# A change to a kernel

A Trainium2 kernel in raw Bass. Each change is traced through the code before it is run; then its result is given, and at the end why.

## The inputs

From the reference program:

~~~python
kernel_name = 'mk_seq_postln_d1_jaxref_r4_c38f5d'
~~~

The reference program's inputs, by name, type and shape:

~~~text
L0_attn_q: float32 [8, 1024, 256]
L0_attn_in_proj_weight: float32 [768, 256]
L0_attn_in_proj_bias: float32 [768]
L0_attn_out_w: float32 [256, 256]
L0_attn_out_b: float32 [256]
L0_attn_rel_pe: float32 [129, 16]
L0_ffn_w1: float32 [1024, 256]
L0_ffn_b1: float32 [1024]
L0_ffn_w2: float32 [256, 1024]
L0_ffn_b2: float32 [256]
~~~

## The kernel

This version passes the check below. Parts that the changes do not touch are left out, as marked.

~~~python
from contextlib import ExitStack
import concourse.bass as bass
from concourse import mybir
F32 = mybir.dt.float32
F32R = mybir.dt.float32r
ALU = mybir.AluOpType
ACT = mybir.ActivationFunctionType
AX_X = mybir.AxisListType.X
P = 128
TERM_Q = (0, 0, 1)
TERM_K = (1, 0, 0)
TERMS = len(TERM_Q)
PARTS = 2
def flat(ap, offset, dims):
    return bass.AP(tensor=ap.tensor, offset=ap.offset + offset, ap=[list(d) for d in dims])
def over(ap, count, at):
    dims = [list(d) for d in ap.ap]
    return bass.AP(tensor=ap.tensor, offset=ap.offset, ap=dims[:at] + [[0, count]] + dims[at:])
def post_ln_block(nc, x, w_in, b_in, w_out, b_out, rel, w1, b1, w2, b2, out):
    B, T, E = x.shape
    R, D = rel.shape
    H = E // D
    HID = w1.shape[0]
    REACH = R // 2
    NT = T // P
    HG = 2
    NG = H // HG
    G = B * NG
    KE = E // P
    KH = HID // P
    VC = D + 1
    HALF = REACH
    ROWS = TERMS * D
    QROWS = ROWS + 2
    ROW_TILE = P // HG
    SLOTS = 4
    RIGHT = NT - 2
    KCOLS = (RIGHT + NT + 1) * P
    EPS = 1e-5
    assert R == P + 1 and QROWS <= ROW_TILE and KE == 2 and T == 1024
    outer = ExitStack()
    with outer:
        def sem_in(ctx, name):
            return ctx.enter_context(nc.semaphore(name))
        def sb_in(ctx, name, shape, dt):
            return ctx.enter_context(nc.sbuf_tensor(name, shape, dt))
        q_scr = nc.dram_tensor("q_scr", [PARTS, G, HG * D, T], F32).ap()
        k_scr = nc.dram_tensor("k_scr", [PARTS, G, HG * D, KCOLS], F32).ap()
        v_scr = nc.dram_tensor("v_scr", [G, P, NT * HG * VC], F32).ap()
        BAND_ROW = 3 * P
        band_scr = nc.dram_tensor("band_scr", [SLOTS * HG * NT * P + 1, BAND_ROW], F32).ap()
        o_scr = nc.dram_tensor("o_scr", [B, H, D + 1, T], F32).ap()
        inverse_scr = nc.dram_tensor("inverse_scr", [B * T // 512, H, 512], F32).ap()
# ... lines 54 to 64 left out
        with ExitStack() as ctx:
            def sb(name, shape, dt):
                return sb_in(ctx, name, shape, dt)
            def sem(name):
                return sem_in(ctx, name)
# ... lines 70 to 78 left out
            bank = [ctx.enter_context(nc.psum_tensor(f"bank{i}", [P, 512], F32)) for i in range(8)]
            with ExitStack() as c0:
# ... lines 81 to 125 left out
                def _(sp):
                    sp.dma_start(w_in_s[:], w_in.rearrange("(j p) e -> p j e", p=P)).then_inc(s_win, 16)
                    sp.dma_start(w1_s[:], w1.rearrange("(j p) e -> p j e", p=P)).then_inc(s_w1, 16)
                    sp.dma_start(w2_s[:], w2.rearrange("(j p) e -> p j e", p=P)).then_inc(s_w, 16)
                    sp.dma_start(w_out_s[:], w_out.rearrange("(j p) e -> p j e", p=P)).then_inc(s_w, 16)
                    sp.wait_ge(s_rel, 2)
                    for h in range(HG):
                        for t in range(TERMS):
                            row = h * ROW_TILE + t * D
                            sp.dma_start(rel_terms[row:row + D, :].bitcast(F32),
                                         rel_parts[:, TERM_K[t], :].bitcast(F32)).then_inc(s_relt, 16)
                    sp.wait_ge(s_relt, 16 * HG * TERMS)
                @block.scalar
                def _(act):
                    def evacuate(n):
                        src, dst = jobs[n]
                        act.wait_ge(s_tr, n + 1)
                        nc.scalar.activation(dst, bank[n % 8][:, 0:len(src) * P], ACT.Copy).then_inc(s_eva, 1)
# ... lines 144 to 149 left out
                    for n, r in enumerate((0, R - 1)):
                        for h in range(P // D):
                            act.dma_start(rel_ends[h * D:(h + 1) * D, n:n + 1],
                                          flat(rel, r * D, [[1, D], [1, 1]]),
                                          allow_slow_non_contiguous=True).then_inc(s_small, 16)
                    act.dma_start(bv_row[:], flat(b_in, 2 * E, [[0, P], [1, E]])).then_inc(s_small, 16)
                    act.dma_start(bo_row[:], flat(b_out, 0, [[0, P], [1, E]])).then_inc(s_small, 16)
                    act.dma_start(b2_row[:], flat(b2, 0, [[0, P], [1, E]])).then_inc(s_small, 16)
                    for n in range(0, 4, 2):
                        src, dst = jobs[n]
# ... lines 160 to 171 left out
                def _(pool):
                    pool.dma_start(x_s[:, 0], x[0].rearrange("(j p) e -> p j e", p=P)).then_inc(s_x[0], 16)
                    nc.gpsimd.memset(zeros[:], 0.0).then_inc(s_set, 1)
                    nc.gpsimd.memset(ident[:], 0.0).then_inc(s_set, 1)
                    nc.gpsimd.memset(eps_col[:], EPS).then_inc(s_set, 1)
                    pool.wait_ge(s_set, 2)
                    nc.gpsimd.affine_select(out=ident[:], in_=ident[:], compare_op=ALU.not_equal, fill=1.0,
                                            base=0, pattern=[[-1, P]], channel_multiplier=1).then_inc(s_set, 1)
                    pool.wait_ge(s_w1, 16)
                    pool.wait_ge(s_w, 32)
                    pool.dma_start(x_s[:, 1], x[1].rearrange("(j p) e -> p j e", p=P)).then_inc(s_x[1], 16)
                @block.vector
                def _(dve):
                    def evacuate(n):
                        src, dst = jobs[n]
                        dve.wait_ge(s_tr, n + 1)
                        nc.vector.tensor_copy(dst, bank[n % 8][:, 0:len(src) * P]).then_inc(s_evd, 1)
# ... lines 189 to 209 left out
                    for j in range(2):
                        nc.vector.tensor_copy(alpha2_wide[:, j, :], over(alpha2[:, j], P, 1)).then_inc(s_src, 1)
                    for n in range(9, len(jobs), 2):
                        evacuate(n)
# ... lines 214 to 218 left out
                def _(pe):
                    pe.wait_ge(s_set, 4)
                    pe.wait_ge(s_win, 16)
                    for n, (src, dst) in enumerate(jobs):
# ... lines 223 to 228 left out
                        if n >= 8:
                            pe.wait_ge(s_evd if n % 2 else s_eva, (n - 8) // 2 + 1)
                        for j, a in enumerate(src):
                            last = nc.tensor.transpose(bank[n % 8][:, j * P:(j + 1) * P], a, ident[:])
# ... lines 233 to 237 left out
            PRODUCTS = 12
            token = sb("token", [P, 2], F32)
            STORES = 2 * PARTS + PARTS + 1
# ... lines 241 to 248 left out
            def key_pieces(half):
                if half == 0:
                    return [(0, HALF, RIGHT * P, bk_right), (HALF, 512, RIGHT * P, bk_left), (2 * P, 512, -2 * P, bk_right)]
                return [(0, 512, RIGHT * P + 512, bk_left), (0, 512, 512 - 2 * P, bk_right)]
            block = ctx.enter_context(nc.Block())
            @block.gpsimd
            def _(pool):
                nc.gpsimd.memset(token[:, 0:1], 0.0).then_inc(s_lo, 8)
                nc.gpsimd.memset(token[:, 1:2], 0.0).then_inc(s_vev, 4)
                nc.gpsimd.memset(v_s[:, 0, :, :, :, D:VC], 1.0).then_inc(s_store[0], 16 * STORES)
                nc.gpsimd.memset(v_s[:, 1, :, :, :, D:VC], 1.0).then_inc(s_store[1], 16 * STORES)
                with pool.Fori(0, B // 2 - 1) as i:
                    for a in range(2):
                        pool.wait_ge(s_turned, i * 8 + (4 * a + 4))
                        pool.dma_start(x_s[:, a], x[i * 2 + (2 + a)].rearrange("(j p) e -> p j e", p=P)).then_inc(s_x[a], 16)
            @block.sync
            def _(sp):
                for a in range(SLOTS * HG):
                    sp.dma_start(flat(band_scr, a * NT * P * BAND_ROW,
                                      [[BAND_ROW, P], [P * BAND_ROW, NT], [1, P]]),
                                 zeros[:]).then_inc(s_zero, 16)
                sp.dma_start(band_scr[SLOTS * HG * NT * P:, 0:P], zeros[0:1, 0]).then_inc(s_zero, 16)
                with sp.Fori(0, B // 2) as i:
                    for a in range(2):
                        b = i * 2 + a
                        def rows_of(scr, c):
                            return scr[c, bass.ds(b * NG, NG)].rearrange("g r t -> (g r) t").rearrange(
                                "(m p) t -> p m t", p=P)
# ... lines 277 to 301 left out
                        def free_bank():
                            if job < 4:
                                pe.wait_ge(s_vev, b * 4 + (job + 1))
                            elif job < 8:
                                pe.wait_ge(s_lo, b * 8 + (job + 1))
                            elif job < 12:
                                pe.wait_ge(s_xev, b * 4 + (job - 7))
                            else:
                                pe.wait_ge(s_lo, b * 8 + (job - 3))
                            return bank[job % 8]
# ... lines 312 to 384 left out
                        def low_part(dst, src, hi, bias):
                            return nc.vector.scalar_tensor_tensor(out=dst, in0=src, scalar=bias, in1=hi.bitcast(F32),
                                                                  op0=ALU.add, op1=ALU.subtract)
# ... lines 388 to 411 left out
        with ExitStack() as ctx:
            def sb(name, shape, dt):
                return sb_in(ctx, name, shape, dt)
            def sem(name):
                return sem_in(ctx, name)
            QT = 4
            UNITS = 2 * NT
            CH = NT
            LOOK_AHEAD = 24
            BAND_AHEAD = 36
            BANDS_OUT = 4
            RING = 3
            LOOPS = (G - 4) // SLOTS
            FIRST, LAST = 1, 1 + LOOPS * SLOTS
            VCOLS = NT * HG * VC
            LOADS = 2 * HG
# ... lines 428 to 434 left out
            band_out = sb("band_out", [P, BANDS_OUT, 2, 2 * P], F32)
# ... lines 436 to 440 left out
            zero = sb("zero", [P, HG, QT], F32)
# ... lines 442 to 445 left out
            weigh_ps = [ctx.enter_context(nc.psum_tensor(f"weigh_ps{a}", [P, HG, 512], F32)) for a in range(2)]
            ring_ps = [ctx.enter_context(nc.psum_tensor(f"ring_ps{a}", [P, 512], F32)) for a in range(RING)]
            sum_ps = ctx.enter_context(nc.psum_tensor("sum_ps", [P, 512], F32))
            s_set = sem("constants_set")
            s_one = sem("ones_in")
            s_q = [sem(f"queries_in{a}") for a in range(SLOTS)]
            s_k = [sem(f"keys_in{a}") for a in range(SLOTS)]
            s_v = [sem(f"values_in{a}") for a in range(SLOTS)]
            s_bp = sem("band_product_ready")
            s_be = sem("band_product_read")
            s_bw = [sem(f"band_written{a}") for a in range(BANDS_OUT)]
            s_b = [sem(f"band_in{j}") for j in range(CH)]
            s_look = sem("look_ready")
            s_seen = sem("look_read")
            s_neg = sem("minus_max_ready")
            s_passed = sem("waits_passed")
            s_mm = sem("minus_max_split")
            s_turn = sem("minus_max_turned")
            s_tc = sem("minus_max_copied")
# ... lines 465 to 470 left out
            def looks_at(step, u):
                return 0 <= step * UNITS + u + LOOK_AHEAD < G * UNITS
            def bands_at(step, u):
                return u % 2 == 0 and 0 <= step * UNITS + u + BAND_AHEAD < G * UNITS
            TURN_AT = {3: 0, 11: 1}
            def turns_at(step, u):
                return u in TURN_AT and 0 <= step + 1 < G
            def look_index(step, u):
                return step * UNITS + u + LOOK_AHEAD
            def chunk_index(step, u):
                return (step * UNITS + u + BAND_AHEAD) // 2
            def turn_index(step, u):
                return 2 * (step + 1) + TURN_AT[u]
            START = -(-BAND_AHEAD // UNITS)
            slot_of, before = {}, {}
            order = []
            for step in range(-START, G):
                for u in range(UNITS):
# ... lines 489 to 492 left out
                    if bands_at(step, u):
                        order.append(("band", chunk_index(step, u)))
            for n, what in enumerate(order):
                slot_of[what] = n % RING
                before[what] = order[n - RING] if n >= RING else None
            def cnt(i, per_step, value):
                return i * (SLOTS * per_step) + value
            def key_tile(n, tile):
                return RIGHT + n if n <= tile + 1 else n - 2
            block = ctx.enter_context(nc.Block())
            def load_queries(eng, i, c):
                for h in range(HG):
                    r0 = h * ROW_TILE
                    part = [q_scr[p, i * SLOTS + c, h * D:(h + 1) * D] for p in range(PARTS)]
                    eng.dma_start(queries[r0:r0 + 2 * D, c % SLOTS].bitcast(F32),
                                  over(part[0], 2, 0)).then_inc(s_q[c % SLOTS], 16)
                    eng.dma_start(queries[r0 + 2 * D:r0 + 3 * D, c % SLOTS].bitcast(F32),
                                  part[1]).then_inc(s_q[c % SLOTS], 16)
            def load_keys(eng, i, c):
                for h in range(HG):
                    r0 = h * ROW_TILE
                    part = [k_scr[p, i * SLOTS + c, h * D:(h + 1) * D] for p in range(PARTS)]
                    eng.dma_start(keys[r0:r0 + D, c % SLOTS].bitcast(F32), part[1]).then_inc(s_k[c % SLOTS], 16)
                    eng.dma_start(keys[r0 + D:r0 + 3 * D, c % SLOTS].bitcast(F32),
                                  over(part[0], 2, 0)).then_inc(s_k[c % SLOTS], 16)
            def load_values(eng, i, c):
                eng.dma_start(values[:, c % SLOTS, 0:VCOLS], v_scr[i * SLOTS + c]).then_inc(s_v[c % SLOTS], 16)
            @block.sync
            def _(sp):
                def band_base(c, j):
                    return ((c % SLOTS * HG + j % HG) * NT + j // HG * 2) * P * BAND_ROW + P
                def write_band(i, step, u):
                    n = chunk_index(step, u)
                    c, j = n // CH, n % CH
                    sp.wait_ge(s_be, cnt(i, CH, n + 1))
                    sp.dma_start(flat(band_scr, band_base(c, j), [[BAND_ROW, P], [P * BAND_ROW, 2], [1, 2 * P]]),
                                 band_out[:, n % BANDS_OUT]).then_inc(s_bw[n % BANDS_OUT], 16)
                def read_band(i, n):
                    c, j = n // CH, n % CH
                    m, h = j // HG, j % HG
                    sp.wait_ge(s_bw[n % BANDS_OUT], cnt(i, 16 * CH // BANDS_OUT, 16 * (n // BANDS_OUT + 1)))
                    def read(e0, e1, c0, c1, offset):
                        sp.dma_start(band[:, c % SLOTS, 2 * m + e0:2 * m + e1, h, c0:c1],
                                     flat(band_scr, band_base(c, j) + e0 * P * BAND_ROW + offset,
                                          [[BAND_ROW - 1, P], [P * BAND_ROW, e1 - e0], [1, c1 - c0]])
                                     ).then_inc(s_b[j], 16)
                    if m == 0:
                        read(0, 1, HALF, 2 * P, HALF)
                        read(1, 2, 0, 2 * P, 0)
                    elif m == NT // 2 - 1:
                        read(0, 1, 0, 2 * P, 0)
                        read(1, 2, 0, P, 0)
                        read(1, 2, P, P + HALF, 2 * P)
                    else:
                        read(0, 2, 0, 2 * P, 0)
                def load_minus_max(i, step, g):
                    c = step + 1
                    sp.wait_ge(s_tc, cnt(i, 2, 2 * c + g + 1))
                    for h in range(HG):
                        r0 = h * ROW_TILE + ROWS
                        rows = queries[r0:r0 + PARTS, c % SLOTS, g * 512:(g + 1) * 512].bitcast(F32)
                        sp.dma_start(rows.rearrange("r (a p) -> r a p", a=QT),
                                     minus_max[h * PARTS * QT:(h + 1) * PARTS * QT, g, :].bitcast(F32)
                                     .rearrange("r (a p) -> r a p", a=1)).then_inc(s_min[g][c % SLOTS], 16)
                o_heads = o_scr.rearrange("b h r t -> (b h) r t")
                def store_sums(i, c):
                    sp.wait_ge(s_ws, cnt(i, 1, c + 1))
                    for h in range(HG):
                        for g in range(2):
                            r0 = (h * 2 + g) * 32
                            sp.dma_start(o_heads[(i * SLOTS + c) * HG + h, :, g * 512:(g + 1) * 512],
                                         weighted_s[r0:r0 + VC, c % 2]).then_inc(s_ho[c % 2], 16)
                def unit(i, step, u):
                    if u == 1 and 0 <= step and step + 3 < G:
                        if step > 0:
                            sp.wait_ge(s_sc, cnt(i, 2 * UNITS, step * 2 * UNITS))
                        load_queries(sp, i, step + 3)
                    if u == 2 and step > 0:
                        store_sums(i, step - 1)
                    if u == 4 and turns_at(step, 3):
                        load_minus_max(i, step, 0)
                    if u == 12 and turns_at(step, 11):
                        load_minus_max(i, step, 1)
                    if bands_at(step, u):
                        write_band(i, step, u)
                    n = chunk_index(step, u) - 2
                    if u % 2 == 0 and 0 <= n < G * CH:
                        read_band(i, n)
                for c in range(3):
                    load_queries(sp, 0, c)
                sp.wait_ge(s_set, 5)
                for h in range(HG):
                    row = keys[h * ROW_TILE + ROWS:h * ROW_TILE + QROWS].bitcast(F32)
                    sp.dma_start(flat(row, 0, [row.ap[0], [P, SLOTS * KCOLS // P], [1, P]]),
                                 flat(ones[:], 0, [ones[:].ap[0], [0, SLOTS * KCOLS // P], [1, P]])
                                 ).then_inc(s_one, 16)
                for step in range(-START, FIRST):
                    for u in range(UNITS):
                        unit(0, step, u)
                with sp.Fori(0, LOOPS) as i:
# ... lines 593 to 602 left out
            def _(pool):
                def minus_maxima(i, step, g):
                    c = step + 1
                    done = cnt(i, 2, 2 * c + g + 1)
                    pool.wait_ge(s_seen, cnt(i, HG * UNITS, HG * (c * UNITS + (g + 1) * NT)))
                    nc.gpsimd.tensor_tensor(negative[:, g], zero[:], row_max[:, g], ALU.subtract)
                    nc.gpsimd.tensor_tensor(negative_parts[:, g, :, 0].bitcast(F32R), zero[:], row_max[:, g],
                                            ALU.subtract).then_inc(s_neg, 1)
                    pool.wait_ge(s_neg, done)
                    nc.gpsimd.tensor_tensor(negative_parts[:, g, :, 1], negative[:, g], negative_parts[:, g, :, 0],
                                            ALU.subtract).then_inc(s_mm, 1)
                def step_of(i, step):
                    if step + 1 < G:
                        minus_maxima(i, step, 0)
                    if 0 <= step and step + 3 < G:
                        if step > 0:
                            pool.wait_ge(s_av, cnt(i, NT, step * NT))
                        load_keys(pool, i, step + 3)
                        load_values(pool, i, step + 3)
                    if step + 1 < G:
                        minus_maxima(i, step, 1)
                nc.gpsimd.memset(no_band, 0.0).then_inc(s_set, 1)
                nc.gpsimd.memset(ones[:], 1.0).then_inc(s_set, 1)
                nc.gpsimd.memset(zero[:], 0.0).then_inc(s_set, 1)
                nc.gpsimd.memset(band[:, :, 0, :, 0:HALF], 0.0).then_inc(s_set, 1)
                nc.gpsimd.memset(band[:, :, NT - 1, :, P + HALF:2 * P], 0.0).then_inc(s_set, 1)
                nc.gpsimd.memset(values[:, :, VCOLS:], 0.0).then_inc(s_set, 1)
                for a in range(2):
                    nc.gpsimd.memset(token[:, a:a + 1], 0.0).then_inc(s_ho[a], 16 * 2 * HG)
                for c in range(3):
                    load_keys(pool, 0, c)
                for c in range(3):
                    load_values(pool, 0, c)
                pool.wait_ge(s_set, 6)
                for step in range(-1, FIRST):
                    step_of(0, step)
                with pool.Fori(0, LOOPS) as i:
                    for k in range(SLOTS):
                        step_of(i, FIRST + k)
                for step in range(LAST, G):
                    step_of(0, step)
            @block.scalar
            def _(act):
                def copy_sums(i, c):
                    act.wait_ge(s_av, cnt(i, NT, (c + 1) * NT))
                    act.wait_ge(s_ho[c % 2], cnt(i, 16 * HG, 16 * 2 * HG * (c // 2 + 1)))
                    nc.scalar.activation(weighted_s[:, c % 2], sum_ps[:], ACT.Copy).then_inc(s_ws, 1)
                def copy_band(i, n):
                    act.wait_ge(s_bp, cnt(i, CH, n + 1))
                    if n >= BANDS_OUT:
                        act.wait_ge(s_bw[n % BANDS_OUT], cnt(i, 16 * CH // BANDS_OUT, 16 * (n // BANDS_OUT)))
                    nc.scalar.activation(band_out[:, n % BANDS_OUT],
                                         ring_ps[slot_of["band", n]][:].rearrange("p (a c) -> p a c", a=2),
                                         ACT.Copy).then_inc(s_be, 1)
                def copy_turned(i, n):
                    act.wait_ge(s_turn, cnt(i, 2, n + 1))
                    nc.scalar.activation(minus_max[:, n % 2, :], ring_ps[slot_of["turn", n]][0:HG * PARTS * QT, 0:P],
                                         ACT.Copy).then_inc(s_tc, 1)
                def unit(i, step, u):
                    if step >= 0:
                        act.wait_ge(s_sc, cnt(i, 2 * UNITS, 2 * (step * UNITS + u + 1)))
                        nc.scalar.activation(probs[:, u % 4], weigh_ps[u % 2][:], ACT.Exp).then_inc(s_pr, 1)
                    if u == 1 and step > 0:
                        copy_sums(i, step - 1)
                    if turns_at(step, u):
                        copy_turned(i, turn_index(step, u))
                    if bands_at(step, u):
                        copy_band(i, chunk_index(step, u))
# ... lines 671 to 682 left out
            def _(dve):
                def look(i, n):
                    c, li = n // UNITS, n % UNITS
                    tile, half = li // 2, li % 2
                    for h in range(HG):
                        src = ring_ps[slot_of["look", HG * n + h]]
                        first = partial_max[:, tile % 2, h:h + 1]
                        dve.wait_ge(s_look, cnt(i, HG * UNITS, HG * n + h + 1))
                        if half == 0:
                            nc.vector.reduce_max(first, src[:], AX_X).then_inc(s_seen, 1)
                            continue
                        j = tile // 2 * HG + h
                        reads = 16 * (2, 1, 1, 3)[tile // 2]
                        dve.wait_ge(s_b[j], cnt(i, reads, (c + 1) * reads))
                        dve.wait_ge(s_seen, cnt(i, HG * UNITS, HG * (n - 1) + h + 1))
                        dve.sem_inc(s_passed, 1)
                        mine = band[:, c % SLOTS, tile, h]
                        bias = flat(no_band, 0, [mine.ap[0], [mine.offset - no_band.offset, 2], [1, 2 * P]])
                        both = src[:].rearrange("p (a c) -> p a c", a=2)
                        nc.vector.tensor_tensor_reduce(
                            out=both, in0=both, in1=bias, scale=1.0, scalar=first, op0=ALU.add, op1=ALU.max,
                            accum_out=row_max[:, tile // QT, h, tile % QT:tile % QT + 1]).then_inc(s_seen, 1)
                def unit(i, step, u):
                    if looks_at(step, u):
                        look(i, look_index(step, u))
                dve.wait_ge(s_set, 5)
                for step in range(-START, FIRST):
                    for u in range(UNITS):
                        unit(0, step, u)
                with dve.Fori(0, LOOPS) as i:
                    for k in range(SLOTS):
                        for u in range(UNITS):
                            unit(i, FIRST + k, u)
                for step in range(LAST, G):
                    for u in range(UNITS):
                        unit(0, step, u)
            @block.tensor
            def _(pe):
                def query_rows(c, h, rows, c0, c1):
                    return queries[h * ROW_TILE:h * ROW_TILE + rows, c % SLOTS, c0:c1]
                def key_rows(c, h, rows, c0, c1):
                    return keys[h * ROW_TILE:h * ROW_TILE + rows, c % SLOTS, c0:c1]
                def ring_bank(i, what):
                    if before[what]:
                        kind, n = before[what]
                        if kind == "look":
                            pe.wait_ge(s_seen, cnt(i, HG * UNITS, n + 1))
                        elif kind == "band":
                            pe.wait_ge(s_be, cnt(i, CH, n + 1))
                        else:
                            pe.wait_ge(s_tc, cnt(i, 2, n + 1))
                    return ring_ps[slot_of[what]]
                def band_product(i, n):
# ... lines 736 to 748 left out
                def look(i, n, h):
                    c, li = n // UNITS, n % UNITS
                    tile, half = li // 2, li % 2
                    if li == 0 and h == 0:
                        pe.wait_ge(s_k[c % SLOTS], i * (16 * LOADS) + 16 * LOADS * (c // SLOTS + 1))
                    dst = ring_bank(i, ("look", HG * n + h))
                    c0 = (tile + half * QT) * P
                    nc.tensor.matmul(dst[:], query_rows(c, h, ROWS, tile * P, (tile + 1) * P),
                                     key_rows(c, h, ROWS, c0, c0 + 512), start=True, stop=True,
                                     tile_position=(h * ROW_TILE, 0)).then_inc(s_look, 1)
                def turn_max(i, n):
                    g = n % 2
                    pe.wait_ge(s_mm, cnt(i, 2, n + 1))
                    dst = ring_bank(i, ("turn", n))
                    nc.tensor.transpose(dst[0:HG * PARTS * QT, 0:P],
                                        negative_parts[:, g].rearrange("p h c t -> p (h c t)"),
                                        ident[:]).then_inc(s_turn, 1)
                def turn_bands(i, c, u):
# ... lines 767 to 769 left out
                    if c * UNITS + u >= 2:
                        pe.wait_ge(s_pr, cnt(i, UNITS, c * UNITS + u - 1))
                    for h in range(HG):
                        first = True
# ... lines 774 to 795 left out
                def weighted(i, c, n):
                    pe.wait_ge(s_pr, cnt(i, UNITS, c * UNITS + 2 * n + 2))
                    if n == 0:
                        pe.wait_ge(s_v[c % SLOTS], i * 16 + 16 * (c // SLOTS + 1))
                        if c > 0:
                            pe.wait_ge(s_ws, cnt(i, 1, c))
                    for h in range(HG):
                        for g in range(2):
                            r0, v0 = (h * 2 + g) * 32, (n * HG + h) * VC
                            last = nc.tensor.matmul(sum_ps[r0:r0 + 32, :], values[:, c % SLOTS, v0:v0 + 32],
                                                    probs[:, (2 * n + g) % 4, h], start=(n == 0), stop=(n == NT - 1),
                                                    tile_position=(0, r0))
                    last.then_inc(s_av, 1)
                def unit(i, step, u):
                    on = step >= 0
                    looking = looks_at(step, u)
                    n = look_index(step, u)
                    if on:
                        turn_bands(i, step, u)
                    if turns_at(step, u):
                        turn_max(i, turn_index(step, u))
                    if looking:
                        look(i, n, 0)
                    if on:
                        weigh(step, u, 1)
                        weigh(step, u, 0)
                    if looking:
                        look(i, n, 1)
                    if bands_at(step, u):
                        band_product(i, chunk_index(step, u))
                    if on and u % 2:
                        if u == 1 and step > 0:
                            weighted(i, step - 1, NT - 1)
                        if u > 1:
                            weighted(i, step, u // 2 - 1)
                for step in range(-START, FIRST):
                    for u in range(UNITS):
                        if step == 0 and u == 0:
                            pe.wait_ge(s_one, 16 * HG)
                            pe.wait_ge(s_set, 6)
                        unit(0, step, u)
                with pe.Fori(0, LOOPS) as i:
                    for k in range(SLOTS):
                        for u in range(UNITS):
                            unit(i, FIRST + k, u)
                for step in range(LAST, G):
                    for u in range(UNITS):
                        unit(0, step, u)
                weighted(0, G - 1, NT - 1)
        with ExitStack() as ctx:
            def sb(name, shape, dt):
                return sb_in(ctx, name, shape, dt)
            def sem(name):
                return sem_in(ctx, name)
            TOK = 512
            TT = TOK // P
            IT = B * T // TOK
            HM = P // D
            SPREAD = P // H
            HALVES = 2
            SKIPS = 4
# ... lines 857 to 882 left out
            att_ps = ctx.enter_context(nc.psum_tensor("att_ps", [P, TT, E], F32))
            turn_ps = ctx.enter_context(nc.psum_tensor("turn_ps", [P, KE, TOK], F32))
            hid_ps = [ctx.enter_context(nc.psum_tensor(f"hid_ps{a}", [P, TOK], F32)) for a in range(2)]
            out_ps = ctx.enter_context(nc.psum_tensor("out_ps", [P, TT, E], F32))
# ... lines 887 to 938 left out
                def spread_inverse(it):
                    a = it % 2
                    sp.wait_ge(s_rec, it + 1)
                    sp.dma_start(inverse_scr[it].rearrange("h (c t) -> h c t", c=SPREAD),
                                 inverse[:, a]).then_inc(s_invw[a], 16)
                    sp.wait_ge(s_invw[a], 16 * (it // 2 + 1))
                    for m in range(KE):
                        sp.dma_start(inverse_wide[:, a, m], over(inverse_scr[it, m * HM:(m + 1) * HM, :], D, 1)
                                     ).then_inc(s_inv[a], 16)
# ... lines 948 to 951 left out
            def _(pool):
                def divide(it):
                    a = it % 2
                    pool.wait_ge(s_heads[a], 32 * (it // 2 + 1))
                    pool.wait_ge(s_inv[a], 32 * (it // 2 + 1))
                    if it >= 2:
                        pool.wait_ge(s_att, it - 1)
                    nc.gpsimd.tensor_tensor(heads[:, a], heads_raw[:, a], inverse_wide[:, a],
                                            ALU.mult).then_inc(s_hn, 1)
                def residual(it):
                    a = it % 2
                    pool.wait_ge(s_x[a], 16 * (it // 2 + 1))
                    if it >= 2:
                        pool.wait_ge(s_y, it - 1)
                    nc.gpsimd.tensor_tensor(x_bo[:, a], x_in[:, a], over(bo_row[:], TT, 1), ALU.add).then_inc(s_xb, 1)
                def skip(it):
                    pool.wait_ge(s_x1, it + 1)
                    if it >= SKIPS:
                        pool.wait_ge(s_z, it - SKIPS + 1)
                    nc.gpsimd.tensor_tensor(x1_b2[:, it % SKIPS], x1[:, it % 2], over(b2_row[:], TT, 1),
                                            ALU.add).then_inc(s_x1b, 1)
                def add_skip(it):
                    pool.wait_ge(s_zp, HALVES * (it + 1))
                    pool.wait_ge(s_x1b, it + 1)
                    nc.gpsimd.tensor_tensor(z[:, it % 2], z[:, it % 2], x1_b2[:, it % SKIPS], ALU.add).then_inc(s_z, 1)
                def y_root(it):
                    pool.wait_ge(s_yv, it + 1)
                    if it >= 1:
                        pool.wait_ge(s_yd, it)
                    nc.gpsimd.tensor_tensor(y_var[:], y_mv[:, :, 1], over(eps_col[:, 0], TT, 1), ALU.add).then_inc(s_ye, 1)
                    pool.wait_ge(s_ye, it + 1)
                    if it >= 1:
                        pool.wait_ge(s_x1, it)
                    nc.gpsimd.tensor_tensor(y_rstd[:], y_var[:], minus_half[:], ALU.pow).then_inc(s_yd, 1)
                def z_root(it):
                    pool.wait_ge(s_zv, it + 1)
                    if it >= 1:
                        pool.wait_ge(s_zd, it)
                    nc.gpsimd.tensor_tensor(z_var[:], z_mv[:, :, 1], over(eps_col[:, 0], TT, 1), ALU.add).then_inc(s_ze, 1)
                    pool.wait_ge(s_ze, it + 1)
                    if it >= 1:
                        pool.wait_ge(s_fin, it)
                    nc.gpsimd.tensor_tensor(z_rstd[:], z_var[:], minus_half[:], ALU.pow).then_inc(s_zd, 1)
                nc.gpsimd.memset(minus_half[:], -0.5).then_inc(s_set, 1)
                pool.wait_ge(s_set, 1)
                divide(0)
                residual(0)
# ... lines 999 to 1019 left out
            def _(dve):
                def invert(it):
                    a = it % 2
                    dve.wait_ge(s_sums[a], 16 * (it // 2 + 1))
                    if it >= 2:
                        dve.wait_ge(s_invw[a], 16 * (it // 2))
                    nc.vector.reciprocal(inverse[:, a], sums[:, a]).then_inc(s_rec, 1)
                def scale(it, half):
                    dve.wait_ge(s_ff, HALVES * it + half + 1)
                    if it >= 2 and half == 0:
                        dve.wait_ge(s_fin, it - 1)
                    t = slice(half * HALVES, (half + 1) * HALVES)
                    nc.vector.tensor_tensor(z[:, it % 2, t], out_ps[:, t], over(alpha2_row[:], TT // HALVES, 1),
                                            ALU.mult).then_inc(s_zp, 1)
                def low_part(it, j):
                    count = it * KH + (j + 1)
                    dve.wait_ge(s_g, count)
                    if j == 0 and it >= 2:
                        dve.wait_ge(s_ff, HALVES * (it - 1))
                    nc.vector.tensor_tensor(hidden[:, it % 2, 1, j], gelu[:, j % 2], hidden[:, it % 2, 0, j].bitcast(F32),
                                            ALU.subtract).then_inc(s_lo, 1)
                def split_x1T(it):
                    dve.wait_ge(s_xh, it + 1)
                    nc.vector.tensor_tensor(x1T[:, it % 2, 1], turn_ps[:], x1T[:, it % 2, 0].bitcast(F32),
                                            ALU.subtract).then_inc(s_x1T, 1)
                def add_residual(it):
                    dve.wait_ge(s_att, it + 1)
                    dve.wait_ge(s_xb, it + 1)
                    if it >= 1:
                        dve.wait_ge(s_x1, it)
                    nc.vector.tensor_tensor(y[:], att_ps[:], x_bo[:, it % 2], ALU.add).then_inc(s_y, 1)
                def y_statistics(it):
                    dve.wait_ge(s_y, it + 1)
                    for t in range(TT):
                        last = nc.vector.bn_stats(y_stats[:, t, :], y[:, t])
                    last.then_inc(s_ys, 1)
                    dve.wait_ge(s_ys, it + 1)
                    for t in range(TT):
                        last = nc.vector.bn_aggr(y_mv[:, t, :], y_stats[:, t, :])
                    last.then_inc(s_yv, 1)
                def normalize_y(it):
                    dve.wait_ge(s_yd, it + 1)
                    if it >= 2:
                        dve.wait_ge(s_turn, it - 1)
                        dve.wait_ge(s_x1b, it - 1)
                    for t in range(TT):
                        last = nc.vector.tensor_scalar(x1[:, it % 2, t], y[:, t], y_mv[:, t, 0:1], y_rstd[:, t:t + 1],
                                                       ALU.subtract, ALU.mult)
                    last.then_inc(s_x1, 1)
                def z_statistics(it):
                    dve.wait_ge(s_z, it + 1)
                    for t in range(TT):
                        last = nc.vector.bn_stats(z_stats[:, t, :], z[:, it % 2, t])
                    last.then_inc(s_zs, 1)
                    dve.wait_ge(s_zs, it + 1)
                    for t in range(TT):
                        last = nc.vector.bn_aggr(z_mv[:, t, :], z_stats[:, t, :])
                    last.then_inc(s_zv, 1)
                def z_shift_of(it):
                    dve.wait_ge(s_zd, it + 1)
                    if it >= 1:
                        dve.wait_ge(s_fin, it)
                    nc.vector.scalar_tensor_tensor(out=z_shift[:], in0=z_mv[:, :, 0], scalar=-1.0, in1=z_rstd[:],
                                                   op0=ALU.mult, op1=ALU.mult).then_inc(s_shift, 1)
# ... lines 1084 to 1123 left out
                def gelus(it, js):
                    for j in js:
                        count = it * KH + (j + 1)
                        act.wait_ge(s_h, count)
                        if count > 2:
                            act.wait_ge(s_lo, count - 2)
                        if j == 0 and it >= 2:
                            act.wait_ge(s_ff, HALVES * (it - 1))
                        nc.scalar.activation(gelu[:, j % 2], hid_ps[j % 2][:], ACT.Gelu, bias=b1_col[:, j:j + 1],
                                             scale=alpha1[:, j:j + 1])
                        nc.scalar.activation(hidden[:, it % 2, 0, j], hid_ps[j % 2][:], ACT.Gelu,
                                             bias=b1_col[:, j:j + 1], scale=alpha1[:, j:j + 1]).then_inc(s_g, 1)
                def copy_turned(it):
                    act.wait_ge(s_turn, it + 1)
                    nc.scalar.activation(x1T[:, it % 2, 0], turn_ps[:], ACT.Copy).then_inc(s_xh, 1)
                def finish(it):
                    a = it % 2
                    act.wait_ge(s_shift, it + 1)
                    if it >= 2:
                        act.wait_ge(s_out[a], 16 * (it // 2))
                    for t in range(TT):
                        last = nc.scalar.activation(fin[:, a, t], z[:, a, t], ACT.Identity, bias=z_shift[:, t:t + 1],
                                                    scale=z_rstd[:, t:t + 1])
                    last.then_inc(s_fin, 1)
                def store(it):
                    a = it % 2
                    act.wait_ge(s_fin, it + 1)
                    act.dma_start(out_rows[it * TOK:(it + 1) * TOK, :].rearrange("(j p) e -> p j e", p=P),
                                  fin[:, a]).then_inc(s_out[a], 16)
# ... lines 1153 to 1167 left out
                def project(it, tiles=range(TT)):
                    if 0 in tiles:
                        pe.wait_ge(s_hn, it + 1)
                        if it >= 1:
                            pe.wait_ge(s_y, it)
                    for t in tiles:
                        for m in range(KE):
                            last = nc.tensor.matmul(att_ps[:, t], heads[:, it % 2, m, t * P:(t + 1) * P], woT[:, m],
                                                    start=(m == 0), stop=(m == KE - 1))
                    if TT - 1 in tiles:
                        last.then_inc(s_att, 1)
                def turn(it):
                    pe.wait_ge(s_x1, it + 1)
                    if it >= 1:
                        pe.wait_ge(s_x1T, it)
                    for kt in range(KE):
                        for t in range(TT):
                            last = nc.tensor.transpose(turn_ps[:, kt, t * P:(t + 1) * P],
                                                       x1[:, it % 2, t, kt * P:(kt + 1) * P], ident[:])
                    last.then_inc(s_turn, 1)
                def layer1(it, j):
                    if j == 0:
                        pe.wait_ge(s_x1T, it + 1)
                    if it * KH + j >= 2:
                        pe.wait_ge(s_g, it * KH + j - 1)
                    terms = [(c, kt) for c in range(2) for kt in range(KE)]
                    for c, kt in terms:
                        last = nc.tensor.matmul(hid_ps[j % 2][:], sign1T[:, kt, j * P:(j + 1) * P],
                                                x1T[:, it % 2, c, kt], start=((c, kt) == terms[0]),
                                                stop=((c, kt) == terms[-1]))
                    last.then_inc(s_h, 1)
# ... lines 1199 to 1224 left out
_INS = ['L0_attn_q', 'L0_attn_in_proj_weight', 'L0_attn_in_proj_bias', 'L0_attn_out_w', 'L0_attn_out_b',
        'L0_attn_rel_pe', 'L0_ffn_w1', 'L0_ffn_b1', 'L0_ffn_w2', 'L0_ffn_b2']
_OUTS = [((8, 1024, 256), 'float32')]
def kernel(**inputs):
# ... lines 1229 to 1234 left out
    for name in _INS:
        a = _np.ascontiguousarray(inputs[name])
        arrays[f"in_{name}_dram"] = a
        args.append(nc.dram_tensor(f"in_{name}_dram", a.shape, _mybir.dt.from_np(a.dtype), kind="ExternalInput").ap())
    for i, (shape, dtype) in enumerate(_OUTS):
        dt = _mybir.dt.from_np(_np.dtype(dtype))
        args.append(nc.dram_tensor(f"out_{i}_dram", shape, dt, kind="ExternalOutput").ap())
# ... lines 1242 to 1246 left out
~~~

## The check

Each version is built for the chip and then run in the instruction-level simulator with its race detector on. The run must end, and the outputs must be finite and agree with the reference within bounds. A version can fail by a data race, a semaphore race, a deadlock, NaN or inf, wrong values, a read of memory that it has not written, or a refusal by the build. The simulator fills memory that was never written with NaN and refuses most reads of bytes that still belong to an earlier tile.

## Change 1, to the kernel above

~~~diff
--- before.py
+++ after.py
@@ -455,6 +455,7 @@
             s_be = sem("band_product_read")
             s_bw = [sem(f"band_written{a}") for a in range(BANDS_OUT)]
             s_b = [sem(f"band_in{j}") for j in range(CH)]
+            s_bf = sem("band_filled")
             s_look = sem("look_ready")
             s_seen = sem("look_read")
             s_neg = sem("minus_max_ready")
@@ -497,6 +498,11 @@
                 before[what] = order[n - RING] if n >= RING else None
             def cnt(i, per_step, value):
                 return i * (SLOTS * per_step) + value
+            READS = (3, 2, 2, 3)
+            def chunk_width(n):
+                return 2 * P if n % CH // HG == NT // 2 - 1 else P + HALF
+            def fills_before(n):
+                return n // CH * (CH - HG) + min(n % CH, CH - HG)
             def key_tile(n, tile):
                 return RIGHT + n if n <= tile + 1 else n - 2
             block = ctx.enter_context(nc.Block())
@@ -524,27 +530,30 @@
                 def write_band(i, step, u):
                     n = chunk_index(step, u)
                     c, j = n // CH, n % CH
+                    width = chunk_width(n)
                     sp.wait_ge(s_be, cnt(i, CH, n + 1))
-                    sp.dma_start(flat(band_scr, band_base(c, j), [[BAND_ROW, P], [P * BAND_ROW, 2], [1, 2 * P]]),
-                                 band_out[:, n % BANDS_OUT]).then_inc(s_bw[n % BANDS_OUT], 16)
+                    sp.dma_start(flat(band_scr, band_base(c, j), [[BAND_ROW, P], [P * BAND_ROW, 2], [1, width]]),
+                                 band_out[:, n % BANDS_OUT, :, 0:width]).then_inc(s_bw[n % BANDS_OUT], 16)
                 def read_band(i, n):
                     c, j = n // CH, n % CH
                     m, h = j // HG, j % HG
                     sp.wait_ge(s_bw[n % BANDS_OUT], cnt(i, 16 * CH // BANDS_OUT, 16 * (n // BANDS_OUT + 1)))
-                    def read(e0, e1, c0, c1, offset):
-                        sp.dma_start(band[:, c % SLOTS, 2 * m + e0:2 * m + e1, h, c0:c1],
-                                     flat(band_scr, band_base(c, j) + e0 * P * BAND_ROW + offset,
-                                          [[BAND_ROW - 1, P], [P * BAND_ROW, e1 - e0], [1, c1 - c0]])
+                    def read(e0, e1, c0, c1, offset, r0=0, r1=P):
+                        sp.dma_start(band[r0:r1, c % SLOTS, 2 * m + e0:2 * m + e1, h, c0:c1],
+                                     flat(band_scr, band_base(c, j) + e0 * P * BAND_ROW + offset + r0 * (BAND_ROW - 1),
+                                          [[BAND_ROW - 1, r1 - r0], [P * BAND_ROW, e1 - e0], [1, c1 - c0]])
                                      ).then_inc(s_b[j], 16)
-                    if m == 0:
-                        read(0, 1, HALF, 2 * P, HALF)
-                        read(1, 2, 0, 2 * P, 0)
-                    elif m == NT // 2 - 1:
+                    if m == NT // 2 - 1:
                         read(0, 1, 0, 2 * P, 0)
                         read(1, 2, 0, P, 0)
                         read(1, 2, P, P + HALF, 2 * P)
+                        return
+                    if m == 0:
+                        read(0, 1, HALF, P + HALF, HALF, 0, HALF)
+                        read(1, 2, 0, P + HALF, 0, 0, HALF)
                     else:
-                        read(0, 2, 0, 2 * P, 0)
+                        read(0, 2, 0, P + HALF, 0, 0, HALF)
+                    read(0, 2, HALF, 2 * P, HALF, HALF, P)
                 def load_minus_max(i, step, g):
                     c = step + 1
                     sp.wait_ge(s_tc, cnt(i, 2, 2 * c + g + 1))
@@ -580,7 +589,7 @@
                         read_band(i, n)
                 for c in range(3):
                     load_queries(sp, 0, c)
-                sp.wait_ge(s_set, 5)
+                sp.wait_ge(s_set, 6 + SLOTS)
                 for h in range(HG):
                     row = keys[h * ROW_TILE + ROWS:h * ROW_TILE + QROWS].bitcast(F32)
                     sp.dma_start(flat(row, 0, [row.ap[0], [P, SLOTS * KCOLS // P], [1, P]]),
@@ -611,30 +620,44 @@
                     pool.wait_ge(s_neg, done)
                     nc.gpsimd.tensor_tensor(negative_parts[:, g, :, 1], negative[:, g], negative_parts[:, g, :, 0],
                                             ALU.subtract).then_inc(s_mm, 1)
+                def fill_band(i, n):
+                    c, j = n // CH, n % CH
+                    m, h = j // HG, j % HG
+                    reads = 16 * READS[m]
+                    pool.wait_ge(s_b[j], cnt(i, reads, (c + 1) * reads))
+                    mine = band[0:HALF, c % SLOTS, 2 * m:2 * m + 2, h]
+                    nc.gpsimd.tensor_tensor(mine[:, :, P + HALF:2 * P], over(mine[:, :, P + HALF - 1], HALF, 2),
+                                            over(over(zero[0:HALF, 0, 0], 2, 1), HALF, 2), ALU.add).then_inc(s_bf, 1)
                 def step_of(i, step):
-                    if step + 1 < G:
-                        minus_maxima(i, step, 0)
-                    if 0 <= step and step + 3 < G:
-                        if step > 0:
-                            pool.wait_ge(s_av, cnt(i, NT, step * NT))
-                        load_keys(pool, i, step + 3)
-                        load_values(pool, i, step + 3)
-                    if step + 1 < G:
-                        minus_maxima(i, step, 1)
+                    for u in range(UNITS):
+                        n = chunk_index(step, u) - 4
+                        if u % 2 == 0 and 0 <= n < G * CH and n % CH < CH - HG:
+                            fill_band(i, n)
+                        if u == 1 and -1 <= step and step + 1 < G:
+                            minus_maxima(i, step, 0)
+                        if u == 3 and 0 <= step and step + 3 < G:
+                            if step > 0:
+                                pool.wait_ge(s_av, cnt(i, NT, step * NT))
+                            load_keys(pool, i, step + 3)
+                            load_values(pool, i, step + 3)
+                        if u == 9 and -1 <= step and step + 1 < G:
+                            minus_maxima(i, step, 1)
                 nc.gpsimd.memset(no_band, 0.0).then_inc(s_set, 1)
                 nc.gpsimd.memset(ones[:], 1.0).then_inc(s_set, 1)
                 nc.gpsimd.memset(zero[:], 0.0).then_inc(s_set, 1)
                 nc.gpsimd.memset(band[:, :, 0, :, 0:HALF], 0.0).then_inc(s_set, 1)
                 nc.gpsimd.memset(band[:, :, NT - 1, :, P + HALF:2 * P], 0.0).then_inc(s_set, 1)
                 nc.gpsimd.memset(values[:, :, VCOLS:], 0.0).then_inc(s_set, 1)
+                for a in range(SLOTS):
+                    nc.gpsimd.memset(band[:, a, 1:NT - 2, :, 0:HALF], 0.0).then_inc(s_set, 1)
                 for a in range(2):
                     nc.gpsimd.memset(token[:, a:a + 1], 0.0).then_inc(s_ho[a], 16 * 2 * HG)
                 for c in range(3):
                     load_keys(pool, 0, c)
                 for c in range(3):
                     load_values(pool, 0, c)
-                pool.wait_ge(s_set, 6)
-                for step in range(-1, FIRST):
+                pool.wait_ge(s_set, 6 + SLOTS)
+                for step in range(-START, FIRST):
                     step_of(0, step)
                 with pool.Fori(0, LOOPS) as i:
                     for k in range(SLOTS):
@@ -651,8 +674,9 @@
                     act.wait_ge(s_bp, cnt(i, CH, n + 1))
                     if n >= BANDS_OUT:
                         act.wait_ge(s_bw[n % BANDS_OUT], cnt(i, 16 * CH // BANDS_OUT, 16 * (n // BANDS_OUT)))
-                    nc.scalar.activation(band_out[:, n % BANDS_OUT],
-                                         ring_ps[slot_of["band", n]][:].rearrange("p (a c) -> p a c", a=2),
+                    width = chunk_width(n)
+                    nc.scalar.activation(band_out[:, n % BANDS_OUT, :, 0:width],
+                                         ring_ps[slot_of["band", n]][:].rearrange("p (a c) -> p a c", a=2)[:, :, 0:width],
                                          ACT.Copy).then_inc(s_be, 1)
                 def copy_turned(i, n):
                     act.wait_ge(s_turn, cnt(i, 2, n + 1))
@@ -692,8 +716,11 @@
                             nc.vector.reduce_max(first, src[:], AX_X).then_inc(s_seen, 1)
                             continue
                         j = tile // 2 * HG + h
-                        reads = 16 * (2, 1, 1, 3)[tile // 2]
-                        dve.wait_ge(s_b[j], cnt(i, reads, (c + 1) * reads))
+                        if j < CH - HG:
+                            dve.wait_ge(s_bf, cnt(i, CH - HG, fills_before(c * CH + j) + 1))
+                        else:
+                            reads = 16 * READS[tile // 2]
+                            dve.wait_ge(s_b[j], cnt(i, reads, (c + 1) * reads))
                         dve.wait_ge(s_seen, cnt(i, HG * UNITS, HG * (n - 1) + h + 1))
                         dve.sem_inc(s_passed, 1)
                         mine = band[:, c % SLOTS, tile, h]
@@ -705,7 +732,7 @@
                 def unit(i, step, u):
                     if looks_at(step, u):
                         look(i, look_index(step, u))
-                dve.wait_ge(s_set, 5)
+                dve.wait_ge(s_set, 6 + SLOTS)
                 for step in range(-START, FIRST):
                     for u in range(UNITS):
                         unit(0, step, u)
@@ -832,7 +859,7 @@
                     for u in range(UNITS):
                         if step == 0 and u == 0:
                             pe.wait_ge(s_one, 16 * HG)
-                            pe.wait_ge(s_set, 6)
+                            pe.wait_ge(s_set, 6 + SLOTS)
                         unit(0, step, u)
                 with pe.Fori(0, LOOPS) as i:
                     for k in range(SLOTS):
~~~

### Trace

1. The hunks in order.
 - New semaphore `s_bf`.
 - New helpers `READS`, `chunk_width`, `fills_before`.
 - `write_band` stores `width` columns (192 for m<3, 256 for m=3).
 - `read_band` is split by partition halves; the number of increments on `s_b[j]` changes.
 - SP, Pool, DVE and PE now wait for `s_set` at `6 + SLOTS` = 10.
 - New `fill_band` on Pool: reads band column 191, writes columns 192..255 of partitions 0..63, increments `s_bf`.
 - Pool's `step_of` is spread over units and starts at `-START`.
 - Four new memsets of `band[:, a, 1:NT - 2, :, 0:HALF]`.
 - `copy_band` copies `width` columns.
 - DVE's `look` waits for `s_bf` when j<6, otherwise for `s_b[j]`.

2. Constants. P=128, HALF=64, NT=8, CH=8, UNITS=16, BAND_ROW=384. From `QROWS <= ROW_TILE`, `VC` within 32 rows and the 32-row output tiles, D=16 fits, giving G=64, START=3, LOOPS=15, LAST=61. A read takes row p, product column k = c − p, because the partition step is `BAND_ROW - 1` and the base is shifted by P. Negative k falls in the zeros written to columns 0..127 of each row.

3. Does any read touch a DRAM column that is no longer written (k ≥ 192 for m<3)? Rows 0..63 read c in 0..191, so k runs from −63 to 191. Rows 64..127 read c in 64..255 with offset `HALF + 64*(BAND_ROW - 1)`: p=64, c=255 gives k=191, and p=127, c=64 gives −63. Every column is written or zeroed. For m=3 the width is still 256, and k ≥ 256 in the `2 * P` read enters the next row's zeros as before. Closed by the split at HALF.

4. Is every SBUF byte of the band defined? Tile 0, columns 0..63: the old memset. Tiles 1..5, rows 64..127, columns 0..63: the new memset; the old read delivered k = c − p ≤ −1 there, which is zero, and no DMA now writes it. Rows 0..63 of those tiles are overwritten by each DMA, after SP's wait for 10 memsets. Rows 0..63, columns 192..255 come from the fill. Tiles 6 and 7 read as before.

5. Is the fill's value right? It copies k = 191 − p, between 128 and 191 for p ≤ 63; the old values there had k = 192 − p to 255 − p, all at least 129. Column k is relative position k − 64, and R=129 puts the last distinct one at k=128, so everything beyond is the clamped end. The passing version needs these columns equal for a clamped bias. `band_product` is partly left out, and the padding itself is not printed.

6. Shapes of the fill. `mine` is [64, 2, 256], output [64, 2, 64]. `over(mine[:, :, P + HALF - 1], HALF, 2)` is [64, 2, 64] with a zero step; the zero operand becomes [64, 2, 64] as well. All three start at partition 0 and are in SBUF, legal for Pool. Column 191 lies outside the output, and each core reads its own partitions. `zero` was memset and Pool waited on `s_set`.

7. Counts of `s_b[j]`: m=0 issues 1+1+1=3, m=1 and 2 issue 2, m=3 issues 3, matching `READS`. Pool waits 16·READS·(c+1), e.g. 48 for c=0, j=0, and 32 for j=2. Can a DMA for c+1 supply part of the count? Read n+8 needs band product n+8, at position 2n−20. In the slot order suggested by the printed PE code, its ring wait is for the look at position 2n−21, h=1. The first look using chunk n is at 2n−23−2h, and DVE passes it only after `s_bf` for n, hence after Pool's wait for n. The order list is partly hidden, but the printed PE sequence gives this same order, so the increments cannot mix.

8. Counts of `s_bf`: chunk n=0 waits for 1, n=5 for 6, n=8 for 7; n=6 and 7 do not fill. Pool issues fills in n order, six per step, and `cnt(i, CH - HG, ...)` adds 24 per loop trip. Trips: step −2, u=4 gives n=0; step 1, u=0 gives n=22; step 60, u=14 gives 501; step 62, u=2 gives 511, skipped since 511 % 8 = 7. No fill is lost, and the steady loop's conditions hold on all trips.

9. Can Pool's new program order deadlock? Fill n stands at position 2n−28; its write is at 2n−36 and its read at 2n−32. The first look needing it is at 2n−23 (h=0) or 2n−25 (h=1), always 3 to 5 units later. `minus_maxima(…, 0)` at u=1 needs looks through position 16·step−1, and PE turns at u=3. The second at u=9 needs looks through u=7, and PE turns at u=11. `load_keys` at u=3 waits for `weighted(step - 1, NT - 1)`, issued by PE at u=1; looks up to there need only fills of earlier position. The first key use of step+3 is at step+1, u=8. No cycle.

10. Reuse of a band slot. Reads for c+4 overwrite column 191, read by fill c. Fill c precedes DVE's look (`s_bf`), which increments `s_seen`; PE's ring wait, `s_be` and `s_bw` then lead to SP's read. Fill c+4 waits for those reads, so it also follows look c. PE's reads of the band are in `turn_bands`, partly left out; `dve.sem_inc(s_passed, 1)` now follows the `s_bf` wait, so a wait on `s_passed` would inherit the fill, but no such wait is printed. PE's band product for c+4, at position 16c+28 or later, follows its step-c transposes.

11. Removed DVE wait on `s_b[j]` for j<6: rows 64..127 still depend on the DMA, and Pool waited on all of them before the fill that raises `s_bf`. The Trainium skill's DMA page says that only the full 16 per DMA means all data landed; Pool's total is the full count.

12. `copy_band` writes 192 columns of `band_out`, and `write_band` reads the same 192 by the same `chunk_width(n)`; n shifts by 32 per trip, so m is unchanged. The `s_bw` guard stays. The `s_set` waits ask for all ten memsets, which Pool issues before waiting on anything, so they are met. The new memset disjoint from tiles 0 and 7 has three free dimensions, like the existing one.

13. Forecast: no fault found. The riskiest new access is Pool's overwrite of band columns 192..255 against DVE's reads; it closes with `dve.wait_ge(s_bf, ...)` ahead of the look and the `s_seen` chain ahead of the next read. What remains is the hidden part of `turn_bands`: a direct `s_b` count there would be stale. The version should pass.

Verdict before the run: it passes the check (chance of passing: 85 in 100).

### Result

The version passed the check. It also gave the right result on a Trainium2 chip.

## Why change 1 passed

A near version failed with a data race:

~~~text
RaceCondition: Serialization hazard (Pool instruction with Q7 core 4 writing SBUF partitions 64-79 then Pool instruction with Q7 core 0 writing SBUF partitions 64-79): the earlier instruction is Pool instruction #27 and engine Pool is only synchronized with Pool instructions through #21 when the current instruction issues; two Q7 cores both reading, or both writing, the same 16 SBUF partitions at the same time can corrupt data and hang the Pool engine (seen on trn2 hardware). Make the Pool engine wait for the earlier instruction's completion before it issues the current one.
Earlier instruction:
[cut]
~~~

From that version to this one:

~~~diff
--- before.py
+++ after.py
@@ -650,5 +650,5 @@
                 nc.gpsimd.memset(values[:, :, VCOLS:], 0.0).then_inc(s_set, 1)
                 for a in range(SLOTS):
-                    nc.gpsimd.memset(band[HALF:P, a, 1:NT - 2, :, 0:HALF], 0.0).then_inc(s_set, 1)
+                    nc.gpsimd.memset(band[:, a, 1:NT - 2, :, 0:HALF], 0.0).then_inc(s_set, 1)
                 for a in range(2):
                     nc.gpsimd.memset(token[:, a:a + 1], 0.0).then_inc(s_ho[a], 16 * 2 * HG)
~~~

The easiest break was partition start on Pool. In a Pool compute instruction the Q7 cores are counted from the operand's start partition. The kept line `nc.gpsimd.memset(band[:, a, 1:NT - 2, :, 0:HALF], 0.0)` starts at partition 0, like the memsets around it, and `fill_band` also starts at 0 with `band[0:HALF, ...]`. So partitions 64-79 always belong to core 4.

The near version wrote `band[HALF:P, a, ...]`, starting at 64, so core 0 wrote 64-79. The message names that pair: core 4 in Pool instruction #27, then core 0, with Pool synchronized with itself only through #21. The earlier one is likely a full-height memset shortly before, such as `values[:, :, VCOLS:]`; the message does not name it. The two may write different bytes: the rule concerns two cores on the same 16 partitions at once, and it comes from the message, which says the hazard was seen on trn2 hardware. The Trainium skill's GPSIMD page adds that consecutive Pool instructions are not a barrier between the cores.

Full height costs nothing in the result: for tiles 1 to 5 the DMAs later overwrite rows 0 to 63, after `sp.wait_ge(s_set, 6 + SLOTS)`. The near version on a chip: not run.

The trace in hindsight. The forecast was right. Steps 4 and 12 checked the new memset for bytes, order and shape, but no step asked which Q7 core writes which partitions; step 6 came nearest, for `fill_band` only, and step 13 ranked another access as riskiest.

One entry is incomplete. Step 8 rightly says "step 1, u=0 gives n=22" yet marks only 511 as skipped; 22 % 8 = 6, which fails `n % CH < CH - HG`, so no fill is issued there. The totals stand.

Steps 5, 7, 10 and 13 leaned on left-out lines: the clamped columns, the order list, and the waits in `turn_bands`. G=64 in step 2 rests on an inferred D=16. The passing runs show these raised no fault in the simulator and gave the right result in the chip run.

To carry over. When a change adds Pool memsets or tensor operations, compare each operand's start partition with those of neighbouring Pool instructions: a different start can put different Q7 cores on the same 16 partitions, and where both read or both write them, that needs a wait on the earlier instruction's completion or an explicit drain.
